# A change to a kernel

A Trainium2 kernel in raw Bass. Each change is traced through the code before it is run; then its result is given, and at the end why.

## The inputs

The reference program's inputs, by name, type and shape:

~~~text
L0_attn_x: float32 [1, 4096, 512]
L0_attn_w_qkv: float32 [1536, 512]
L0_attn_w_out: float32 [512, 512]
L0_attn_w_c1: float32 [128, 512]
L0_attn_w_c2: float32 [1, 128]
L0_ffn_w_gate: int8 [512, 2048]
L0_ffn_w_up: int8 [512, 2048]
L0_ffn_w_down: int8 [2048, 512]
L0_ffn_s_gate: float32 [2048]
L0_ffn_s_up: float32 [2048]
L0_ffn_s_down: float32 [512]
~~~

## The kernel

This version passes the check below. Parts that the changes do not touch are left out, as marked.

~~~python
from contextlib import ExitStack
import concourse.bass as bass
from concourse import mybir
F32 = mybir.dt.float32
F16 = mybir.dt.float16
BF16 = mybir.dt.bfloat16
I32 = mybir.dt.int32
ALU = mybir.AluOpType
ACT = mybir.ActivationFunctionType
AX = mybir.AxisListType
P = 128
EMB = 512
HEADS = 16
HEAD_DIM = EMB // HEADS
HALF = HEAD_DIM // 2
WINDOW = 64
REACH = WINDOW + 32
INTER = 2048
EPS = 1e-5
SCALE = float(HEAD_DIM) ** -0.5
KC = EMB // P
TILE = 512
NB = TILE // P
HG = 4
NG = HEADS // HG
STEPS = NB * NG
# ... lines 27 to 31 left out
def done(kind, instruction, steps=1):
    instruction.then_inc(kind[0], steps)
def wait(kind, eng, tile, n):
    sem, per_tile = kind
    value = tile * per_tile + (n + 1)
    if isinstance(value, int) and value <= 0:
        return
    eng.wait_ge(sem, value)
def free_view(ap, dims, offset=0):
    return bass.AP(ap.tensor, ap.offset + offset, [list(ap.ap[0])] + [list(d) for d in dims])
def build(nc, x, xT, w_qkvT, w_outT, w_gate, w_up, w_down, s_gate, s_up, s_down, rope, mask_mid, mask_first, unit,
          out):
    I8 = mybir.dt.int8
    w_gate, w_up, w_down = (w.bitcast(I8) for w in (w_gate, w_up, w_down))
    S = x.shape[0]
    NT = S // TILE
    ctx = ExitStack()
    with ctx:
        def sb(name, shape, dt):
            return ctx.enter_context(nc.sbuf_tensor(name, shape, dt))
        def sem(name):
            return ctx.enter_context(nc.semaphore(name))
        wqkv = sb("wqkv", [P, KC, 3 * EMB], F32)
        w_sums = sb("w_sums", [P, 3, KC // 2, EMB], F32)
        wout = sb("wout", [P, KC, EMB], F32)
        wg = sb("wg", [P, KC, INTER], F16)
        wu = sb("wu", [P, KC, INTER], F16)
# ... lines 59 to 82 left out
        v_own = sb("v_own", [P, NB, HEADS, 2, HEAD_DIM], F16)
        v_cross = sb("v_cross", [P, NB + 1, HEADS, 2, HEAD_DIM], F16)
        probs = sb("probs", [P, 2, HG, P], F32)
        row_sum = sb("row_sum", [P, 2, HG], F32)
        v_ratio = sb("v_ratio", [P, 2], F32)
        v_scale = sb("v_scale", [P, 2], F32)
# ... lines 89 to 93 left out
        ffn_tmp = sb("ffn_tmp", [P, 2, TILE], F32)
# ... lines 95 to 106 left out
        x_rows = qkT[:, 0:2, :, :].rearrange("p s h c -> p (s h c)").bitcast(F32).rearrange("p (b n) -> p b n", b=NB)
# ... lines 108 to 114 left out
        o_rows = v_own[:, :, :, :, :].rearrange("p b h z d -> p (b h z d)").bitcast(F32)\
# ... lines 116 to 128 left out
        rope_other = [fuse32[:, i * EMB:(i + 1) * EMB] for i in range(4)]
        wd32 = wd[:, :, :].rearrange("p s n -> p (s n)").bitcast(F32)
        first_rope_other = [wd32[:, (NB + i) * EMB:(NB + i + 1) * EMB] for i in range(4)]
        bank = [ctx.enter_context(nc.psum_tensor(f"bank{i}", [P, 512], F32)) for i in range(8)]
        bank32 = [b[:, :] for b in bank]
        S_BANKS, O_BANK = (4, 6, 5), 7
# ... lines 135 to 139 left out
        DOWN_BANKS = (5, 7)
        FIRST_PARTS = (2, 2, 1, 1)
# ... lines 142 to 147 stand in the diff
        qk_done = ev("qk_done", NB)
        first_product = ev("first_product", 2)
        second_product = ev("second_product", 2)
        fifth_product = ev("fifth_product", 2)
        sixth_product = ev("sixth_product", 2)
        seventh_product = ev("seventh_product", 2)
        scores_done = ev("scores_done", STEPS)
        pv_done = ev("pv_done", STEPS)
        gate_done = ev("gate_done", STEPS)
        up_done = ev("up_done", STEPS)
# ... lines 158 to 162 left out
        proj_done = ev("proj_done", NB)
        v_high = ev("v_high", NB)
# ... lines 165 to 172 left out
        x_summed = ev("x_summed", 8)
# ... lines 174 to 189 stand in the diff
        rope_read = ev("rope_read", NB)
        rope_done = ev("rope_done", NB)
        qk_low = ev("qk_low", NB)
        first_qk_low = sem("first_qk_low")
# ... lines 194 to 197 left out
        fuse_low = ev("fuse_low", STEPS)
        sum_inverted = ev("sum_inverted", STEPS)
        probs_ready = ev("probs_ready", STEPS)
        probs_low = ev("probs_low", STEPS)
        v_low = ev("v_low", NB)
# ... lines 203 to 206 left out
        proj_read = ev("proj_read", NB)
# ... lines 208 to 224 left out
        passed = sem("passed")
# ... lines 226 to 231 left out
        wout_in, wffn_in, const_in, sdown_in = sem("wout_in"), sem("wffn_in"), sem("const_in"), sem("sdown_in")
# ... lines 233 to 261 left out
        def wait_xT(eng, a, j):
            if isinstance(a, int) and a == 0 and j < 2:
                for k in range(KC):
                    eng.wait_ge(first_xT_in[k], 16)
            else:
                wait(xT_in[j], eng, a - 1 if j < 2 else a, 15)
        def qk_banks(j, ffn):
            even, odd = (QK_BANKS if ffn else FIRST_QK_BANKS)[j]
# ... lines 270 to 279 stand in the diff
            flat = (ffn_tmp[:, :, :].rearrange("p a n -> p (a n)"), probs[:, :, :, :].rearrange("p a h c -> p (a h c)"))[i]
            return flat.rearrange("p (s k t) -> p s k t", s=4, k=KC // 2)
# ... lines 282 to 285 left out
        def w_quarters():
            low, high = slice(0, KC // 2), slice(KC // 2, KC)
# ... lines 288 to 301 stand in the diff
        V_FIRST, V_FIFTH, V_SIXTH, V_THIRD, V_SEVENTH, V_SECOND, V_FOURTH = range(7)
# ... lines 303 to 306 left out
        def added_o(i, s):
            if i == 0:
                return wg[:, s, SWAPPED:2 * SWAPPED].bitcast(F32).rearrange("p (k t) -> p k t", k=KC // 2)
            return x1T[:, 0, :, :].rearrange("p k t -> p (k t)").bitcast(F32)\
                .rearrange("p (s k t) -> p s k t", s=4, k=KC // 2)[:, s, :, :]
# ... lines 312 to 315 left out
        def added_out(n):
# ... lines 317 to 325 stand in the diff
            return bank32[FIRST_PROJ_BANKS[j]]
# ... lines 327 to 374 left out
        def _(sp):
# ... lines 376 to 396 left out
            def first_turn_qk(j):
# ... lines 398 to 400 left out
                for part in range(FIRST_PARTS[j]):
                    for z in range(2):
                        at = (z * HEADS + part * heads) * P
                        sp.dma_start_transpose(turned_block(z, j)[:, part * heads:(part + 1) * heads, :],
                                               split_flat[j % 2][:, at:at + heads * P]).then_inc(first_qkT_in[j][part], 16)
            def first_turn_one(j, z):
# ... lines 407 to 410 left out
                sp.sem_inc(passed, 1)
# ... lines 412 to 417 stand in the diff
                                 v_own[src, j, :, :, :].rearrange("p h z d -> p (h z d)")).then_inc(v_cross_in[j][0], 16)
            def load_rows(a, j):
                if j == 0:
                    wait(scores_done, sp, a, 2 * NG - 1)
                sp.dma_start(x_rows[:, j, :], x[bass.ds(a * TILE + j * P, P), :]).then_inc(rows_in, 16)
# ... lines 423 to 514 left out
        def _(pool):
# ... lines 516 to 531 left out
            def keep_x1(a, j, ffn):
# ... lines 533 to 538 left out
                pool.sem_inc(passed, 1)
                done(x1_moved, pool.tensor_copy(x1[:, j, :], rows_place(ffn)[:, j, :]))
            def sum_first_x(i):
                sums = x_sums(i)
                front_low, front_high, back_low, back_high = x_quarters(i)
                before_it = 4 * (1 - i)
# ... lines 545 to 581 stand in the diff
                last.then_inc(w_summed, 1)
            def add_out_weights(a, f, n):
                low_left, low_right, high_left, high_right = out_quarters()
                if n == 0:
                    wait(up_done, pool, f, 3)
# ... lines 587 to 611 left out
            def reload_columns(a):
                wait(proj_done, pool, a, NB - 1)
                pool.sem_inc(passed, 1)
# ... lines 615 to 626 stand in the diff
                    last = pool.tensor_tensor(*low_operands(j, i, ffn), ALU.subtract)
# ... lines 628 to 640 left out
            def first():
# ... lines 642 to 656 left out
                for i in range(FIRST_TURNED):
# ... lines 658 to 672 stand in the diff
                for j in range(2, NB):
                    keep_x1(a, j, ffn)
            def body(t, attn, ffn, more, loads=False):
# ... lines 676 to 679 left out
                for s in range(STEPS):
                    if attn and s:
# ... lines 682 to 689 stand in the diff
                        add_front_o(a, f, s - 11)
                    if loads and s in (6, 8, 10, 12):
                        if s == 6:
                            wait(qk_low, pool, 0, NB - 1)
                            pool.sem_inc(passed, 1)
                            wait(pv_done, pool, 0, STEPS - 1)
# ... lines 696 to 701 left out
                if attn:
                    for j in range(NB):
# ... lines 704 to 711 stand in the diff
# ... lines 712 to 724 left out
        def _(pe):
            def product(dst, pairs, onto=False):
                for i, (lhsT, rhs) in enumerate(pairs):
                    last = pe.matmul(dst, lhsT, rhs, start=(i == 0 and not onto), stop=(i == len(pairs) - 1),
                                     skip_group_check=onto)
                return last
            def quarter(dst, lhsT, rhs, onto=False):
                return product(dst, [(lhsT[:, k, :], rhs[:, k, :]) for k in range(KC // 2)], onto)
# ... lines 733 to 766 left out
            def pair_second(a, i):
                front_low, front_high, back_low, back_high = x_quarters(i)
                low_even, odd_less_even, high_even, high_odd = w_quarters()
                done(second_product, quarter(pair_banks(i)[0], front_high, high_even))
# ... lines 771 to 783 stand in the diff
                done(qk_done, quarter(pair_banks(i)[1], x_sums(i)[:, 3, :, :], high_odd, True))
# ... lines 785 to 791 stand in the diff
                wait(*((proj_read, pe, a - 1, NB - 1) if i == 0 else (down_read, pe, a - 2, NB - 1)))
                pair_first(a, i)
                wait(x_summed, pe, a - 1, 7)
# ... lines 795 to 800 left out
            def values_first(a, i):
                front_low, front_high, back_low, back_high = x_quarters(i)
                low_left, right_less_left, high_left, high_right = v_quarters()
                wait(rope_read, pe, a, i)
                done(v_product[i], quarter(v_places(i)[3], front_low, low_left))
# ... lines 806 to 823 stand in the diff
                done(v_product[i], quarter(v_places(i)[0], front_high, high_left))
            def values_fourth(a, i):
# ... lines 826 to 835 stand in the diff
                values_seventh(a, 0)
                values_sixth(a, 1)
                values_second(a, 0)
                values_fourth(a, 0)
                values_third(a, 1)
                values_seventh(a, 1)
                scores(a, 0, True)
                scores(a, 1, True)
                values_second(a, 1)
                values_fourth(a, 1)
# ... lines 846 to 913 left out
            def project_o(a, j, ffn):
# ... lines 915 to 917 left out
                wait(*((rope_read, pe, a, NB - 1), (probs_ready, pe, a, STEPS - 1), (probs_ready, pe, a, STEPS - 3),
# ... lines 919 to 945 stand in the diff
                done(xmax_spread, pe.matmul(bank32[0][:, 0:P], free_view(next_max[:, :], [[0, P]]), unit_rows[:, :],
# ... lines 947 to 975 left out
            def first():
# ... lines 977 to 1027 left out
                wait(x_summed, pe, a, 3)
                pe.wait_ge(w_summed, 3)
                pair_fifth(a + 1, 1)
                pair_sixth(a + 1, 1)
# ... lines 1032 to 1037 stand in the diff
                    project_values(a)
                for s in range(STEPS):
# ... lines 1040 to 1047 left out
                    if s == 0:
                        pe.wait_ge(wffn_in, 2 * 16)
                        for half in range(2):
# ... lines 1051 to 1058 stand in the diff
                        wait(v_added, pe, a - 1, 2 * s + 1)
                    elif s == 1:
                        wait(proj_read, pe, f, 3)
# ... lines 1062 to 1083 left out
                        spread_maximum(a)
# ... lines 1085 to 1090 stand in the diff
            def copy(dst, src, scale=1.0):
                return act.activation(dst, src, ACT.Copy, scale=scale)
# ... lines 1093 to 1101 left out
            def split_high(a, j, ffn, parts=range(4)):
                wait(rope_done, act, a, j)
                if j >= 2:
                    wait_qkT(act, a, j - 2)
                for i in parts:
                    z, odd = i // 2, i % 2
                    src = free_view(rope_place(j, ffn)[2 * odd], [[HALF, HEADS], [0, 2], [1, HALF]], z * EMB // 2)
                    twice = slice(0, 2) if z == 0 else slice(0, 4, 2)
                    done(qk_high, copy(qk_split[j % 2][:, z, :, twice, odd * HALF:(odd + 1) * HALF], src))
            def keep_v(a, j, ffn):
# ... lines 1112 to 1118 stand in the diff
                wait(v_done, act, a, j)
                done(v_high, copy(v_own[:, j, :, 0, :], v_bank(j).rearrange("p (h d) -> p h d", h=HEADS),
                                  v_scale[:, 1:2]))
            def keep_value_product(a, i, dst, src, n):
                wait(v_product[i], act, a - 1, n)
                done(v_products_kept[i], copy(dst, src, v_scale[:, 1:2]))
# ... lines 1125 to 1137 stand in the diff
                copy(v_cross[0:WINDOW, 0, :, :, :].rearrange("p h z d -> p (h z d)"),
# ... lines 1139 to 1142 left out
            def keep_fifth(a, i):
                wait(fifth_product, act, a - 1, turn_of(i))
                done(products_kept, copy(kept_products(i)[1], pair_banks(i)[1]))
            def keep_sixth(a, i):
                wait(sixth_product, act, a - 1, turn_of(i))
                done(products_kept, copy(kept_products(i)[2], pair_banks(i)[2]))
# ... lines 1149 to 1165 stand in the diff
                wait(bias_done, act, a, s)
# ... lines 1167 to 1217 left out
            def body(t, attn, ffn, more):
                a, f = t, t - 1
                if attn:
                    keep_values_first(a, 0)
# ... lines 1222 to 1235 stand in the diff
                    exponentials(a, 1, ffn)
                for s in range(STEPS):
                    if attn and s >= 2 and s % 2 == 0:
                        keep_probs_high(a, s - 1, ffn)
                    if attn and s >= 2:
# ... lines 1241 to 1246 stand in the diff
                    if attn and s == 0:
# ... lines 1248 to 1250 left out
                    if s:
# ... lines 1252 to 1267 stand in the diff
                    if more and j == 2:
# ... lines 1269 to 1297 left out
        def _(dve):
# ... lines 1299 to 1349 left out
            def add_back_o(a, n):
# ... lines 1351 to 1360 left out
                else:
# ... lines 1362 to 1405 stand in the diff
                                                      in0=v_bank(j).rearrange("p (h d) -> p h d", h=HEADS),
# ... lines 1407 to 1466 left out
            def start_x1(a, j, ffn):
                wait(proj_read, dve, a, j)
                moments(ln1_chain, a, 3 * j, rows_place(ffn)[:, j, :], j % 2)
# ... lines 1470 to 1530 left out
            def sum_x(a, f):
                wait(fuse_low, dve, f, STEPS - 1)
                wait(probs_low, dve, a - 1, STEPS - 1)
# ... lines 1534 to 1551 stand in the diff
                    wait(xmax_spread, dve, a - 1, 0)
# ... lines 1553 to 1667 left out
            def front(t, more, attn=True):
# ... lines 1669 to 1688 left out
                swiglu(f, STEPS - 1)
# ... lines 1690 to 1712 stand in the diff
# ... lines 1713 to 1833 left out
    row, column = np.arange(WINDOW)[:, None], np.arange(P)[None, :]
# ... lines 1835 to 1861 left out
~~~

## The check

Each version is built for the chip and then run in the instruction-level simulator with its race detector on. The run must end, and the outputs must be finite and agree with the reference within bounds. A version can fail by a data race, a semaphore race, a deadlock, NaN or inf, wrong values, a read of memory that it has not written, or a refusal by the build. The simulator fills memory that was never written with NaN and refuses most reads of bytes that still belong to an earlier tile.

## Change 1, to the kernel above

~~~diff
--- before.py
+++ after.py
@@ -142,6 +142,7 @@
         LAST_HALVES = (slice(0, 3 * EMB // 4), slice(3 * EMB // 4, EMB))
         STORED_HALVES = (slice(0, EMB // 2), slice(EMB // 2, EMB))
         LAST_BANKS = (6, 7)
+        kept_v_weights = nc.dram_tensor("kept_v_weights", (P, NB - 1, HEADS * HEAD_DIM), F32, kind="Internal").ap()
         def ev(name, per_tile):
             return sem(name), per_tile
         v_done = ev("v_done", NB)
@@ -174,16 +175,17 @@
         v_product = [ev(f"v_product{i}", 7) for i in range(2)]
         v_products_kept = [ev(f"v_products_kept{i}", 4) for i in range(2)]
         v_added = ev("v_added", NB)
-        v_weights_added = ev("v_weights_added", 3)
+        v_weights_added = sem("v_weights_added")
+        v_weights_kept = sem("v_weights_kept")
+        v_weights_in = ev("v_weights_in", 16)
         v_weights_lessened = sem("v_weights_lessened")
         o_product = ev("o_product", 12)
-        o_products_kept = ev("o_products_kept", 8)
-        o_summed = ev("o_summed", 8)
+        o_first_kept = ev("o_first_kept", 2)
+        o_summed = ev("o_summed", 16)
         front_o_added = ev("front_o_added", 4)
         back_o_added = ev("back_o_added", 4)
         out_weights_added = ev("out_weights_added", 4)
         columns_in = ev("columns_in", 32)
-        late_columns_in = ev("late_columns_in", 32)
         w_summed = sem("w_summed")
         k_carried = ev("k_carried", 1)
         tables_scaled = ev("tables_scaled", 1)
@@ -270,10 +272,12 @@
             return bank32[even], bank32[odd]
         def pair_banks(i):
             return qk_banks(2 * i, True) + qk_banks(2 * i + 1, True)
-        def late_rows(n):
-            return wg[:, n, LATE:].bitcast(F32)
+        def v_rows(j):
+            if j == NB - 1:
+                return v_cross[:, NB, :, :, :].rearrange("p h z d -> p (h z d)").bitcast(F32)
+            return ffn_tmp[:, 0, :] if j == 1 else y[:, j // 2, :]
         def kept_products(i):
-            return rope_other if i == 0 else [late_rows(n) for n in range(KC)]
+            return rope_other if i == 0 else [o_rows[:, n, :] for n in range(NB)]
         def turn_of(i):
             return i - 1
         def x_sums(i):
@@ -288,14 +292,13 @@
             even, odd = slice(0, EMB), slice(EMB, 2 * EMB)
             return wqkv[:, low, even], wqkv[:, low, odd], wqkv[:, high, even], wqkv[:, high, odd]
         HALF_EMB = EMB // 2
-        LATE = INTER // 2
         SWAPPED = 4 * P
         def v_quarters():
             low, high = slice(0, KC // 2), slice(KC // 2, KC)
             left, right = slice(2 * EMB, 2 * EMB + HALF_EMB), slice(2 * EMB + HALF_EMB, 3 * EMB)
             return wqkv[:, low, left], wqkv[:, low, right], wqkv[:, high, left], wqkv[:, high, right]
         def added_v_weights(n):
-            return wu[:, n, LATE:].bitcast(F32).rearrange("p (k t) -> p k t", k=KC // 2)
+            return v_cross[:, 1 + n, :, :, :].rearrange("p h z d -> p (h z d)").bitcast(F32)                .rearrange("p (k t) -> p k t", k=KC // 2)
         def v_places(i):
             front, back = bank32[2 * i], bank32[2 * i + 1]
             return front[:, 0:HALF_EMB], front[:, HALF_EMB:], back[:, 0:HALF_EMB], back[:, HALF_EMB:]
@@ -317,9 +320,26 @@
             home = (wg, wu)[n // 2]
             return home[:, n % 2 * (KC // 2):(n % 2 + 1) * (KC // 2), 0:SWAPPED].bitcast(F32)
         def o_places(i):
-            outer, inner = bank32[2 * i], bank32[2 * i + 1]
-            return outer[:, 0:HALF_EMB], outer[:, HALF_EMB:], inner[:, 0:HALF_EMB], inner[:, HALF_EMB:]
-        O_FIRST, O_SEVENTH, O_SIXTH, O_FOURTH, O_FIFTH, O_THIRD = range(6)
+            return tuple(bank32[b][:, 0:HALF_EMB] for b in ((0, 1, 4, 6), (2, 3, 4, 6))[i])
+        def o_kept_products(i):
+            flat = (ffn_tmp[:, :, :].rearrange("p a n -> p (a n)"), probs[:, :, :, :].rearrange("p a h c -> p (a h c)"))
+            first, third, fourth, second = [flat[part == 3 if i == 0 else part != 3][:, at * HALF_EMB:(at + 1) * HALF_EMB]
+                                            for part, at in enumerate(((0, 1, 2, 0), (1, 2, 3, 3))[i])]
+            return first, second, third, fourth
+        def o_kept_rows(i):
+            first, second, third, fourth = o_kept_products(i)
+            return (free_view(first, [[2 * HALF_EMB, 2], [1, HALF_EMB]]), free_view(third, [[HALF_EMB, 2], [1, HALF_EMB]]))
+        SUM_BACK_RIGHT = (0, 0)
+        SUM_FRONT_LEFT = (1, 4)
+        SUM_SECOND = (2, 1)
+        SUM_THIRD = (3, 3)
+        SUM_FOURTH = (4, 2)
+        SUM_BACK = (5, 5)
+        SUM_BACK_LEFT = (6, 6)
+        SUM_FRONT = (7, 7)
+        def wait_o_sum(eng, a, i, place):
+            wait(o_summed, eng, a - 1, 8 * i + place[i])
+        O_FIRST, O_SEVENTH, O_SECOND, O_SIXTH, O_FIFTH, O_FOURTH = range(6)
         def v_bank(j):
             return bank32[FIRST_V_BANKS[j]]
         def proj_bank(j):
@@ -412,6 +432,11 @@
                 sp.dma_start_transpose(turned_block(z, j), split_flat[j % 2][:, z * HEADS * P:(z + 1) * HEADS * P])\
                     .then_inc(first_qkT_in[j][0], 16)
             def cross_v(a, j):
+                if j == 0 and not (isinstance(a, int) and a == 0):
+                    wait(v_product[1], sp, a - 1, V_FOURTH)
+                    sp.sem_inc(passed, 1)
+                    sp.wait_ge(v_weights_kept, 3 * 16)
+                    sp.sem_inc(passed, 1)
                 wait(v_low, sp, a, j)
                 for src, dst, b in ((slice(0, WINDOW), slice(WINDOW, P), j), (slice(WINDOW, P), slice(0, WINDOW), j + 1)):
                     sp.dma_start(v_cross[dst, b, :, :, :].rearrange("p h z d -> p (h z d)"),
@@ -545,37 +570,41 @@
                 wait(probs_low, pool, 0, STEPS - 1)
                 for j in (2 * i, 2 * i + 1):
                     wait_xT(pool, 1, j)
-                pool.tensor_tensor(sums[:, 0, :, :], back_low, back_high, ALU.add).then_inc(x_summed[0], 1)
-                pool.tensor_tensor(sums[:, 2, :, :], front_low, back_low, ALU.subtract).then_inc(x_summed[0], 1)
+                pool.tensor_tensor(sums[:, 1, :, :], back_low, back_high, ALU.add).then_inc(x_summed[0], 1)
+                pool.tensor_tensor(sums[:, 0, :, :], front_low, back_low, ALU.subtract).then_inc(x_summed[0], 1)
                 pool.wait_ge(x_summed[0], before_it + 1)
-                pool.tensor_tensor(sums[:, 1, :, :], sums[:, 0, :, :], front_low, ALU.subtract).then_inc(x_summed[0], 1)
+                pool.tensor_tensor(sums[:, 2, :, :], sums[:, 1, :, :], front_low, ALU.subtract).then_inc(x_summed[0], 1)
                 pool.wait_ge(x_summed[0], before_it + 3)
-                pool.tensor_tensor(sums[:, 3, :, :], front_high, sums[:, 1, :, :], ALU.subtract).then_inc(x_summed[0], 1)
+                pool.tensor_tensor(sums[:, 3, :, :], front_high, sums[:, 2, :, :], ALU.subtract).then_inc(x_summed[0], 1)
             def lessen_v_weights():
                 low_left, low_right, high_left, high_right = v_quarters()
                 wait(v_done, pool, 0, NB - 1)
                 pool.tensor_tensor(low_right, low_right, low_left, ALU.subtract).then_inc(v_weights_lessened, 1)
-            def add_v_weights(a, f):
+            def add_v_weights():
                 low_left, right_less_left, high_left, high_right = v_quarters()
                 second, third, fourth = (added_v_weights(n) for n in range(3))
-                if isinstance(a, int) and a == 1:
-                    pool.wait_ge(v_weights_lessened, 1)
-                else:
-                    wait(up_done, pool, f, STEPS - 1)
-                done(v_weights_added, pool.tensor_tensor(second, high_right, right_less_left, ALU.subtract))
-                wait(v_weights_added, pool, a - 1, 0)
-                done(v_weights_added, pool.tensor_tensor(fourth, high_left, second, ALU.subtract))
-                done(v_weights_added, pool.tensor_tensor(third, second, low_left, ALU.subtract))
+                wait(pv_done, pool, 0, STEPS - 1)
+                pool.wait_ge(v_weights_lessened, 1)
+                pool.tensor_tensor(second, high_right, right_less_left, ALU.subtract).then_inc(v_weights_added, 1)
+                pool.wait_ge(v_weights_added, 1)
+                pool.tensor_tensor(fourth, high_left, second, ALU.subtract).then_inc(v_weights_added, 1)
+                pool.tensor_tensor(third, second, low_left, ALU.subtract).then_inc(v_weights_in[0], 16)
+            def keep_v_weights():
+                pool.wait_ge(v_weights_added, 2)
+                pool.sem_inc(passed, 1)
+                pool.wait_ge(v_weights_in[0], 16)
+                for n in range(3):
+                    pool.dma_start(kept_v_weights[:, n], added_v_weights(n)).then_inc(v_weights_kept, 16)
             def sum_w(step):
                 low_even, low_odd, high_even, high_odd = w_quarters()
                 if step == 0:
-                    last = pool.tensor_tensor(w_sums[:, 1, :, :], high_odd, low_odd, ALU.subtract)
+                    last = pool.tensor_tensor(w_sums[:, 2, :, :], high_odd, low_odd, ALU.subtract)
                 elif step == 1:
                     pool.wait_ge(w_summed, 1)
-                    last = pool.tensor_tensor(w_sums[:, 0, :, :], w_sums[:, 1, :, :], low_even, ALU.add)
+                    last = pool.tensor_tensor(w_sums[:, 1, :, :], w_sums[:, 2, :, :], low_even, ALU.add)
                 elif step == 2:
                     pool.wait_ge(w_summed, 2)
-                    last = pool.tensor_tensor(w_sums[:, 2, :, :], high_even, w_sums[:, 0, :, :], ALU.subtract)
+                    last = pool.tensor_tensor(w_sums[:, 0, :, :], high_even, w_sums[:, 1, :, :], ALU.subtract)
                 else:
                     wait(qk_done, pool, 1, 1)
                     last = pool.tensor_tensor(low_odd, low_odd, low_even, ALU.subtract)
@@ -615,12 +644,6 @@
                 for src, dst, columns in ((w_gate, wg, slice(0, 2 * SWAPPED)), (w_up, wu, slice(0, SWAPPED))):
                     done(columns_in, pool.dma_start(dst[:, :, columns],
                                                     src.rearrange("(k p) n -> p k n", p=P)[:, :, columns]), 16)
-            def reload_late_columns(a, f, attn):
-                wait(*((v_low, pool, a, NB - 1) if attn else (proj_read, pool, f, NB - 1)))
-                pool.sem_inc(passed, 1)
-                for src, dst in ((w_gate, wg), (w_up, wu)):
-                    done(late_columns_in, pool.dma_start(dst[:, :, LATE:],
-                                                         src.rearrange("(k p) n -> p k n", p=P)[:, :, LATE:]), 16)
             def split_low(a, j, ffn, parts=range(4)):
                 for i in parts:
                     wait(qk_high, pool, a, 4 * j + i)
@@ -658,15 +681,15 @@
                     pool.wait_ge(first_probsT_in[i], 16 * STEPS // FIRST_TURNED)
                 wait(pv_done, pool, a, STEPS - 5)
                 for src, dst in ((w_gate, wg), (w_up, wu)):
-                    pool.dma_start(dst[:, :, 0:LATE], src.rearrange("(k p) n -> p k n", p=P)[:, :, 0:LATE])\
-                        .then_inc(wffn_in, 16)
+                    pool.dma_start(dst[:, :, :], src.rearrange("(k p) n -> p k n", p=P)).then_inc(wffn_in, 16)
                 sum_w(3)
                 sum_first_x(0)
                 split_low(a + 1, 0, True, range(2))
                 invert_deviation1(a, 2)
                 split_low(a + 1, 0, True, range(2, 4))
                 lessen_v_weights()
-                add_v_weights(a + 1, None)
+                add_v_weights()
+                keep_v_weights()
                 for j in range(2):
                     keep_x1(a, j, ffn)
                 invert_deviation1(a, 3)
@@ -682,8 +705,6 @@
                         split_probs(a, s - 1, ffn)
                     if s:
                         split_fuse(f, s - 1)
-                    if s == 2:
-                        reload_late_columns(a, f, attn)
                     if attn and 5 <= s < 9:
                         add_out_weights(a, f, s - 5)
                     if attn and 11 <= s < 15:
@@ -704,8 +725,6 @@
                         invert_deviation1(a, j)
                         if j == 1:
                             reload_columns(a)
-                if more:
-                    add_v_weights(a + 1, f)
                 for j in range(NB):
                     i = 2 + j % 2
                     wait(ln2_chain, pool, f, 4 * j + 3)
@@ -771,13 +790,13 @@
             def pair_fifth(a, i):
                 low_even, odd_less_even, high_even, high_odd = w_quarters()
                 pe.wait_ge(w_summed, 4)
-                done(fifth_product, quarter(pair_banks(i)[1], x_sums(i)[:, 0, :, :], odd_less_even))
+                done(fifth_product, quarter(pair_banks(i)[1], x_sums(i)[:, 1, :, :], odd_less_even))
             def pair_sixth(a, i):
                 wait(products_kept, pe, a - 1, 4 * turn_of(i))
-                done(sixth_product, quarter(pair_banks(i)[2], x_sums(i)[:, 1, :, :], w_sums[:, 0, :, :], True))
+                done(sixth_product, quarter(pair_banks(i)[2], x_sums(i)[:, 2, :, :], w_sums[:, 1, :, :], True))
             def pair_seventh(a, i):
                 wait(products_kept, pe, a - 1, 4 * turn_of(i) + 2)
-                done(seventh_product, quarter(pair_banks(i)[2], x_sums(i)[:, 2, :, :], w_sums[:, 1, :, :], True))
+                done(seventh_product, quarter(pair_banks(i)[2], x_sums(i)[:, 0, :, :], w_sums[:, 2, :, :], True))
             def pair_third(a, i):
                 low_even, odd_less_even, high_even, high_odd = w_quarters()
                 wait(products_kept, pe, a - 1, 4 * turn_of(i) + 1)
@@ -785,7 +804,7 @@
             def pair_fourth(a, i):
                 front_low, front_high, back_low, back_high = x_quarters(i)
                 wait(products_kept, pe, a - 1, 4 * turn_of(i) + 3)
-                done(qk_done, quarter(pair_banks(i)[2], back_high, w_sums[:, 2, :, :], True))
+                done(qk_done, quarter(pair_banks(i)[2], back_high, w_sums[:, 0, :, :], True))
             def project_pair(a, i):
                 for j in (2 * i, 2 * i + 1):
                     wait_xT(pe, a, j)
@@ -806,18 +825,19 @@
             def values_fifth(a, i):
                 low_left, right_less_left, high_left, high_right = v_quarters()
                 wait(x_summed, pe, a - 1, 7)
-                wait(v_weights_added, pe, a - 1, 2)
-                done(v_product[i], quarter(v_places(i)[1], x_sums(i)[:, 0, :, :], right_less_left))
+                pe.wait_ge(v_weights_lessened, 1)
+                done(v_product[i], quarter(v_places(i)[1], x_sums(i)[:, 1, :, :], right_less_left))
             def values_sixth(a, i):
                 wait(v_products_kept[i], pe, a - 1, 0)
-                done(v_product[i], quarter(v_places(i)[3], x_sums(i)[:, 1, :, :], added_v_weights(0), True))
+                wait(v_weights_in, pe, a - 1, 15)
+                done(v_product[i], quarter(v_places(i)[3], x_sums(i)[:, 2, :, :], added_v_weights(0), True))
             def values_third(a, i):
                 low_left, right_less_left, high_left, high_right = v_quarters()
                 wait(v_products_kept[i], pe, a - 1, 1)
                 done(v_product[i], quarter(v_places(i)[1], x_sums(i)[:, 3, :, :], high_right, True))
             def values_seventh(a, i):
                 wait(v_products_kept[i], pe, a - 1, 2)
-                done(v_product[i], quarter(v_places(i)[3], x_sums(i)[:, 2, :, :], added_v_weights(1), True))
+                done(v_product[i], quarter(v_places(i)[3], x_sums(i)[:, 0, :, :], added_v_weights(1), True))
             def values_second(a, i):
                 front_low, front_high, back_low, back_high = x_quarters(i)
                 low_left, right_less_left, high_left, high_right = v_quarters()
@@ -826,10 +846,11 @@
                 front_low, front_high, back_low, back_high = x_quarters(i)
                 wait(v_products_kept[i], pe, a - 1, 3)
                 done(v_product[i], quarter(v_places(i)[2], back_high, added_v_weights(2)))
-            def project_values(a):
+            def begin_values(a):
                 values_first(a, 0)
                 values_fifth(a, 0)
                 values_first(a, 1)
+            def project_values(a):
                 values_sixth(a, 0)
                 values_third(a, 0)
                 values_fifth(a, 1)
@@ -919,27 +940,34 @@
                        (probs_ready, pe, a, STEPS - 2))[j])
                 done(proj_done, product(proj_bank(j), [(o_rows[:, j, k * P:(k + 1) * P], wout[:, k, :]) for k in range(KC)]))
             def project_o_pair(a, i):
-                second, chain, third, other = o_places(i)
+                front_left, front_right, back_left, back_right = o_places(i)
                 front_low, front_high, back_low, back_high = o_quarters(i)
                 low_left, low_right, high_left, high_right = out_quarters()
                 added = front_o_added if i == 0 else back_o_added
+                def quarter(dst, lhsT, rhs):
+                    return product(dst, [(lhsT[:, k, :], rhs[:, k, :]) for k in range(KC // 2)])
                 wait(fused, pe, a - 1, STEPS - 2 + i)
                 wait(o_kept, pe, a, 4 * i + 1)
-                done(o_product, quarter(chain, front_low, low_left))
+                done(o_product, quarter(front_left, front_low, low_left))
                 wait(added, pe, a - 1, 1 - i)
+                if i == 0:
+                    wait(probs_ready, pe, a, STEPS - 1)
+                else:
+                    wait_o_sum(pe, a, 0, SUM_THIRD)
                 wait(out_weights_added, pe, a - 1, 3)
-                done(o_product, quarter(other, added_o(i, 2), added_out(2)))
+                done(o_product, quarter(back_right, added_o(i, 2), added_out(2)))
+                wait(o_first_kept, pe, a - 1, i)
+                done(o_product, quarter(front_left, front_high, high_left))
                 wait(added, pe, a - 1, 2)
-                wait(o_products_kept, pe, a - 1, 4 * i)
-                done(o_product, quarter(chain, added_o(i, 1), added_out(1), True))
-                wait(o_products_kept, pe, a - 1, 4 * i + 1)
-                done(o_product, quarter(other, back_high, added_out(3), True))
-                wait(o_products_kept, pe, a - 1, 4 * i + 2)
-                done(o_product, quarter(chain, added_o(i, 0), added_out(0), True))
+                if i:
+                    wait_o_sum(pe, a, 0, SUM_BACK_LEFT)
+                done(o_product, quarter(back_left, added_o(i, 1), added_out(1)))
+                done(o_product, quarter(front_right, added_o(i, 0), added_out(0)))
+                wait_o_sum(pe, a, i, SUM_SECOND)
+                done(o_product, quarter(back_left, back_high, added_out(3)))
                 wait(added, pe, a - 1, 3)
-                done(o_product, quarter(third, added_o(i, 3), high_right))
-                wait(o_products_kept, pe, a - 1, 4 * i + 3)
-                done(proj_done, quarter(second, front_high, high_left), 2)
+                wait_o_sum(pe, a, i, SUM_FOURTH)
+                done(proj_done, quarter(front_right, added_o(i, 3), high_right), 2)
             def spread_maximum(a):
                 wait(xmax_found, pe, a - 1, 0)
                 wait(proj_read, pe, a, 1)
@@ -1032,6 +1060,7 @@
                 pair_third(a + 1, 1)
                 pair_seventh(a + 1, 1)
                 pair_fourth(a + 1, 1)
+                begin_values(a + 1)
             def body(t, attn, ffn, more):
                 a, f = t, t - 1
                 if attn:
@@ -1051,8 +1080,6 @@
                             wait_x1T(pe, f, half)
                     if s == 0:
                         wait(columns_in, pe, f - 1, 31)
-                    if s == STEPS // 2:
-                        wait(late_columns_in, pe, f, 31)
                     if s >= 2:
                         wait(gated, pe, f, s - 2)
                     elif attn:
@@ -1085,6 +1112,7 @@
                 if more:
                     for i in range(2):
                         project_pair(a + 1, i)
+                    begin_values(a + 1)
             bodies(pe, first, body)
         @block.scalar
         def _(act):
@@ -1112,7 +1140,7 @@
                 if ffn:
                     wait(proj_done, act, a - 1, j)
                     wait(v_added, act, a - 1, j)
-                    done(v_high, copy(v_own[:, j, :, 0, :], late_rows(j).rearrange("p (h d) -> p h d", h=HEADS)))
+                    done(v_high, copy(v_own[:, j, :, 0, :], v_rows(j).rearrange("p (h d) -> p h d", h=HEADS)))
                     return
                 if j == 0:
                     act.wait_ge(v_setup, V_SETUP_STEPS)
@@ -1125,13 +1153,13 @@
             def keep_values_first(a, i):
                 if i == 0:
                     wait(pair_summed, act, a - 1, 3 * turn_of(1) + 2)
-                keep_value_product(a, i, late_rows(2 * i)[:, 0:HALF_EMB], v_places(i)[3], V_FIRST)
+                keep_value_product(a, i, v_rows(2 * i)[:, 0:HALF_EMB], v_places(i)[3], V_FIRST)
             def keep_values_fifth(a, i):
-                keep_value_product(a, i, late_rows(2 * i + 1)[:, HALF_EMB:], v_places(i)[1], V_FIFTH)
+                keep_value_product(a, i, v_rows(2 * i + 1)[:, HALF_EMB:], v_places(i)[1], V_FIFTH)
             def keep_values_sixth(a, i):
-                keep_value_product(a, i, late_rows(2 * i)[:, HALF_EMB:], v_places(i)[3], V_SIXTH)
+                keep_value_product(a, i, v_rows(2 * i)[:, HALF_EMB:], v_places(i)[3], V_SIXTH)
             def keep_values_seventh(a, i):
-                keep_value_product(a, i, late_rows(2 * i + 1)[:, 0:HALF_EMB], v_places(i)[3], V_SEVENTH)
+                keep_value_product(a, i, v_rows(2 * i + 1)[:, 0:HALF_EMB], v_places(i)[3], V_SEVENTH)
             def carry_v(a):
                 wait(scale_chain, act, a - 1, 7)
                 wait_v_cross(act, a - 1, NB - 1)
@@ -1149,17 +1177,16 @@
             def keep_seventh(a, i):
                 wait(seventh_product, act, a - 1, turn_of(i))
                 done(products_kept, copy(kept_products(i)[3], pair_banks(i)[2]))
-            def keep_o_product(a, i, dst, src, n):
-                wait(o_product, act, a - 1, 6 * i + n)
-                done(o_products_kept, copy(dst, src))
+            def load_v_weights(a):
+                wait(pv_done, act, a, STEPS - 1)
+                act.sem_inc(passed, 1)
+                act.wait_ge(v_weights_kept, 3 * 16)
+                done(v_weights_in, act.dma_start(v_cross[:, 1:NB, :, :, :].rearrange("p b h z d -> p b (h z d)").bitcast(F32),
+                                                 kept_v_weights), 16)
             def keep_o_first(a, i):
-                keep_o_product(a, i, late_rows(2 * i)[:, 0:HALF_EMB], o_places(i)[1], O_FIRST)
-            def keep_o_seventh(a, i):
-                keep_o_product(a, i, late_rows(2 * i)[:, HALF_EMB:], o_places(i)[3], O_SEVENTH)
-            def keep_o_sixth(a, i):
-                keep_o_product(a, i, late_rows(2 * i + 1)[:, HALF_EMB:], o_places(i)[1], O_SIXTH)
-            def keep_o_fifth(a, i):
-                keep_o_product(a, i, late_rows(2 * i + 1)[:, 0:HALF_EMB], o_places(i)[1], O_FIFTH)
+                wait(o_product, act, a - 1, 6 * i + O_FIRST)
+                wait(*((probs_low, act, a, STEPS - 2) if i else (fuse_low, act, a - 1, STEPS - 2)))
+                done(o_first_kept, copy(o_kept_products(i)[0], o_places(i)[0]))
             def squares(dst, src, unused):
                 act.activation(unused, src, ACT.Square, accum_out=dst).then_inc(v_setup, 1)
             def exponentials(a, s, ffn):
@@ -1222,14 +1249,14 @@
                     keep_values_fifth(a, 0)
                     keep_values_first(a, 1)
                     keep_values_sixth(a, 0)
-                    split_high(a, 2, ffn)
                     keep_values_fifth(a, 1)
                     keep_values_seventh(a, 0)
                     keep_values_sixth(a, 1)
+                    split_high(a, 2, ffn)
+                    keep_values_seventh(a, 1)
                     split_high(a, 3, ffn)
                     keep_v(a, 0, ffn)
                     keep_v(a, 1, ffn)
-                    keep_values_seventh(a, 1)
                     exponentials(a, 0, ffn)
                     keep_v(a, 2, ffn)
                     keep_v(a, NB - 1, ffn)
@@ -1241,6 +1268,8 @@
                         exponentials(a, s, ffn)
                     if attn and s >= 2 and s % 2:
                         keep_probs_high(a, s - 1, ffn)
+                    if attn and s == 0:
+                        wait(v_low, act, a, 1)
                     gate_tanh(f, s)
                     if attn and s - 1 in SPLIT_AT:
                         wait_qkT(act, a, 2 + SPLIT_AT.index(s - 1))
@@ -1252,16 +1281,12 @@
                         keep_fuse_high(f, s - 1)
                 if attn:
                     keep_probs_high(a, STEPS - 1, ffn)
-                    keep_o_first(a, 0)
                 keep_fuse_high(f, STEPS - 1)
                 if attn:
-                    keep_o_seventh(a, 0)
-                    keep_o_sixth(a, 0)
-                    keep_o_fifth(a, 0)
-                    keep_o_first(a, 1)
-                    keep_o_seventh(a, 1)
-                    keep_o_sixth(a, 1)
-                    keep_o_fifth(a, 1)
+                    for i in range(2):
+                        keep_o_first(a, i)
+                    if more:
+                        load_v_weights(a)
                     for j in range(NB):
                         split_x1_high(a, j, ffn)
                 for j in range(NB):
@@ -1362,44 +1387,63 @@
                     wait(back_o_added, dve, a - 1, 2)
                     last = dve.tensor_tensor(added_o(1, 3), front_high, added_o(1, 1), ALU.subtract)
                 done(back_o_added, last)
+            def sum_o_second(a, i):
+                first, second, third, fourth = o_kept_products(i)
+                wait(o_first_kept, dve, a - 1, i)
+                wait(*((fuse_low, dve, a - 1, STEPS - 1) if i else (probs_low, dve, a, STEPS - 2)))
+                wait(o_product, dve, a - 1, 6 * i + O_SIXTH)
+                done(o_summed, dve.tensor_tensor(second, o_places(i)[2], first, ALU.add))
+            def sum_o_third(a, i):
+                first, second, third, fourth = o_kept_products(i)
+                wait_o_sum(dve, a, i, SUM_SECOND)
+                if i:
+                    wait(probs_low, dve, a, STEPS - 1)
+                done(o_summed, dve.tensor_tensor(third, o_places(i)[3], second, ALU.add))
+            def sum_o_fourth(a, i):
+                first, second, third, fourth = o_kept_products(i)
+                wait(*((probs_low, dve, a, STEPS - 1) if i else (fuse_low, dve, a - 1, STEPS - 1)))
+                wait(o_product, dve, a - 1, 6 * i + O_FIFTH)
+                wait_o_sum(dve, a, i, SUM_SECOND)
+                done(o_summed, dve.tensor_tensor(fourth, o_places(i)[1], second, ALU.add))
             def add_to_rows(rows, values):
                 return dve.scalar_tensor_tensor(out=rows, in0=values, scalar=v_scale[:, 0:1], in1=rows,
                                                 op0=ALU.mult, op1=ALU.add)
-            def outer_rows(i):
-                return free_view(x_rows[:, 2 * i, :], [[EMB + HALF_EMB, 2], [1, HALF_EMB]])
-            def inner_rows(i):
-                return free_view(x_rows[:, 2 * i, :], [[1, EMB]], HALF_EMB)
-            def in_halves(row):
-                return row.rearrange("p (z n) -> p z n", z=2)
-            def add_outer_kept(a, i):
+            def add_back_right(a, i):
                 if i == 0:
                     dve.wait_ge(rows_in, a * 16 * NB)
-                wait(o_products_kept, dve, a - 1, 4 * i + 1)
-                done(o_summed, add_to_rows(outer_rows(i), in_halves(late_rows(2 * i))))
-            def add_inner_kept(a, i):
-                wait(o_products_kept, dve, a - 1, 4 * i + 3)
-                done(o_summed, add_to_rows(inner_rows(i), late_rows(2 * i + 1)))
-            def add_outer(a, i):
+                wait(o_product, dve, a - 1, 6 * i + O_SEVENTH)
+                done(o_summed, add_to_rows(x_rows[:, 2 * i + 1, HALF_EMB:], o_places(i)[3]))
+            def add_front_left(a, i):
+                wait(o_product, dve, a - 1, 6 * i + O_SECOND)
+                done(o_summed, add_to_rows(x_rows[:, 2 * i, 0:HALF_EMB], o_places(i)[0]))
+            def add_back(a, i):
+                wait_o_sum(dve, a, i, SUM_THIRD)
+                wait_o_sum(dve, a, i, SUM_FOURTH)
+                rows = x_rows[:, 2 * i + 1, :].rearrange("p (z n) -> p z n", z=2)
+                done(o_summed, add_to_rows(rows, o_kept_rows(i)[1]))
+            def add_back_left(a, i):
+                wait(o_product, dve, a - 1, 6 * i + O_FOURTH)
+                wait_o_sum(dve, a, i, SUM_BACK)
+                done(o_summed, add_to_rows(x_rows[:, 2 * i + 1, 0:HALF_EMB], o_places(i)[2]))
+            def add_front(a, i):
+                wait_o_sum(dve, a, i, SUM_FRONT_LEFT)
+                wait_o_sum(dve, a, i, SUM_FOURTH)
+                rows = x_rows[:, 2 * i, :].rearrange("p (z n) -> p z n", z=2)
+                done(o_summed, add_to_rows(rows, o_kept_rows(i)[0]))
+            def add_front_right(a, i):
                 wait(proj_done, dve, a, 2 * i + 1)
-                wait(o_summed, dve, a - 1, 4 * i)
-                done(o_summed, add_to_rows(outer_rows(i), in_halves(bank32[2 * i])))
-            def add_inner(a, i):
-                wait(o_product, dve, a - 1, 6 * i + O_THIRD)
-                wait(o_summed, dve, a - 1, 4 * i + 1)
-                done(o_summed, add_to_rows(inner_rows(i), bank32[2 * i + 1]))
-            def proj_added(a, i):
-                wait(o_summed, dve, a - 1, 4 * i + 3)
-                dve.sem_inc(proj_read[0], 2)
+                wait_o_sum(dve, a, i, SUM_FRONT)
+                done(proj_read, add_to_rows(x_rows[:, 2 * i, HALF_EMB:], o_places(i)[1]), 2)
             def add_v(a, j):
                 i, back = j // 2, j % 2
                 wait(v_products_kept[i], dve, a - 1, 2 + back)
                 wait(v_product[i], dve, a - 1, V_FOURTH if back else V_SECOND)
-                done(v_added, dve.scalar_tensor_tensor(out=late_rows(j), in0=bank32[j], scalar=v_scale[:, 1:2],
-                                                       in1=late_rows(j), op0=ALU.mult, op1=ALU.add))
+                done(v_added, dve.scalar_tensor_tensor(out=v_rows(j), in0=bank32[j], scalar=v_scale[:, 1:2],
+                                                       in1=v_rows(j), op0=ALU.mult, op1=ALU.add))
             def split_v(a, j, ffn):
                 wait(v_high, dve, a, j)
                 if ffn:
-                    done(v_low, dve.tensor_tensor(v_own[:, j, :, 1, :], late_rows(j).rearrange("p (h d) -> p h d", h=HEADS),
+                    done(v_low, dve.tensor_tensor(v_own[:, j, :, 1, :], v_rows(j).rearrange("p (h d) -> p h d", h=HEADS),
                                                   v_own[:, j, :, 0, :], ALU.subtract))
                     return
                 done(v_low, dve.scalar_tensor_tensor(out=v_own[:, j, :, 1, :],
@@ -1534,18 +1578,18 @@
                 n = 8 * (a - 1)
                 for i in range(2):
                     front_low, front_high, back_low, back_high = x_quarters(i)
-                    done(x_summed, dve.tensor_tensor(x_sums(i)[:, 0, :, :], back_low, back_high, ALU.add))
+                    done(x_summed, dve.tensor_tensor(x_sums(i)[:, 1, :, :], back_low, back_high, ALU.add))
                 for i in range(2):
                     front_low, front_high, back_low, back_high = x_quarters(i)
                     dve.wait_ge(x_summed[0], n + i + 1)
-                    done(x_summed, dve.tensor_tensor(x_sums(i)[:, 1, :, :], x_sums(i)[:, 0, :, :], front_low, ALU.subtract))
+                    done(x_summed, dve.tensor_tensor(x_sums(i)[:, 2, :, :], x_sums(i)[:, 1, :, :], front_low, ALU.subtract))
                 for i in range(2):
                     front_low, front_high, back_low, back_high = x_quarters(i)
-                    done(x_summed, dve.tensor_tensor(x_sums(i)[:, 2, :, :], front_low, back_low, ALU.subtract))
+                    done(x_summed, dve.tensor_tensor(x_sums(i)[:, 0, :, :], front_low, back_low, ALU.subtract))
                 for i in range(2):
                     front_low, front_high, back_low, back_high = x_quarters(i)
                     dve.wait_ge(x_summed[0], n + i + 3)
-                    done(x_summed, dve.tensor_tensor(x_sums(i)[:, 3, :, :], front_high, x_sums(i)[:, 1, :, :], ALU.subtract))
+                    done(x_summed, dve.tensor_tensor(x_sums(i)[:, 3, :, :], front_high, x_sums(i)[:, 2, :, :], ALU.subtract))
             def next_scales(a, ffn):
                 big, bits = power[:, 0:1], power[:, 0:1].bitcast(I32)
                 if ffn:
@@ -1690,23 +1734,31 @@
                 if attn:
                     keep_o(a, STEPS // 2 - 2)
                     add_back_o(a, 0)
-                    add_outer_kept(a, 0)
-                    add_inner_kept(a, 0)
-                    add_inner(a, 0)
-                    add_outer(a, 0)
-                    proj_added(a, 0)
+                    add_back_right(a, 0)
+                    add_front_left(a, 0)
+                    sum_o_second(a, 0)
+                    sum_o_third(a, 0)
+                    sum_o_fourth(a, 0)
+                    add_back(a, 0)
+                    add_back_left(a, 0)
+                    add_front(a, 0)
+                    add_front_right(a, 0)
                     keep_o(a, STEPS // 2 - 1)
                     add_back_o(a, 1)
                     add_back_o(a, 2)
+                    add_back_right(a, 1)
+                    start_x1(a, 0, ffn)
+                    sum_o_second(a, 1)
                     add_back_o(a, 3)
-                    start_x1(a, 0, ffn)
-                    add_outer_kept(a, 1)
+                    sum_o_fourth(a, 1)
+                    sum_o_third(a, 1)
+                    add_front_left(a, 1)
                     start_x1(a, 1, ffn)
                     finish_x1(a, 0, ffn)
-                    add_inner_kept(a, 1)
-                    add_inner(a, 1)
-                    add_outer(a, 1)
-                    proj_added(a, 1)
+                    add_back(a, 1)
+                    add_back_left(a, 1)
+                    add_front(a, 1)
+                    add_front_right(a, 1)
                     start_x1(a, 2, ffn)
                     finish_x1(a, 1, ffn)
                     split_x1(a, 0, ffn)
~~~

### Trace

1. Hunks in order.
   - New DRAM tensor `kept_v_weights` (128, 3, 512) F32.
   - Semaphores: `v_weights_kept`, `v_weights_in` and `o_first_kept` are new. `o_summed` goes to 16 a tile. The late-column semaphore goes.
   - `v_rows` (y, ffn_tmp, v_cross block 4) replaces `late_rows`. `kept_products(1)` moves to `o_rows`. `added_v_weights` moves to v_cross blocks 1..3.
   - `o_places` now takes banks (0,1,4,6) and (2,3,4,6), half of each. `o_kept_products` lies in ffn_tmp and probs.
   - SP `cross_v` gains two waits. Pool renumbers sums, saves weights and loads wg/wu whole.
   - PE gets renumbered operands, `begin_values` moved earlier, and a new order in `project_o_pair`.
   - ACT gets moved copies, `load_v_weights` and a wait at s == 0. DVE gets new projection sums.

2. Renumbering. Old x_sums slots 0,1,2 become 1,2,0. Readers: fifth takes 1, sixth 2, seventh 0, and slot 3 is unchanged. In w_sums the old 1,0,2 become 2,1,0; sixth reads 1, seventh 2, fourth 0. The waits count increments, and the order of increments is unchanged on Pool and DVE. The values agree.

3. Does `v_rows(1)` destroy live sums? x_sums(0) is all of ffn_tmp, 1024 floats in four slots of 256. `keep_values_fifth(a, 0)` writes floats 256..511, slot 1, after V_FIFTH, whose matmul reads slot 1. `keep_values_seventh(a, 0)` writes 0..255, slot 0, after V_SEVENTH, which reads slot 0. Slots 2 and 3 are untouched. The renumbering serves exactly this. Later `gate_tanh(f, 0)` may reuse ffn_tmp; the added `wait(v_low, act, a, 1)` puts it after `split_v` of row 1. `keep_v(a, 1, ffn)` stands earlier on ACT, so that wait has its producer's input.

4. v_cross as weight storage. A block is 16·2·32 F16 = 512 F32, viewed as 2 × 256. Tile 0: Pool waits `pv_done` 16 before writing blocks 1..3. It adds second, waits 1, then adds fourth and third; the third adds 16 to `v_weights_in`. `keep_v_weights` waits 2 and 16, then issues three DMAs, giving 48. For a = 1 PE waits 0·16+16 = 16. After tile 1, ACT waits `pv_done` and 48, and its DMA brings 32; PE for a = 2 waits 32. No wait of 16 can be met by the ACT DMA, since that comes after PV of tile 1.

5. Overwriting those weights: `cross_v(a, 0)` waits `v_product[1]`, V_FOURTH, the last PE read of them, then 48 for the saving DMAs. Blocks for j > 0 follow on SP. Block 4 holds `v_rows(3)`; the DMA into it is `cross_v(a, 3)`, behind `v_low` of 3. The carry's position is left out. It reads the preceding tile's block 4, so it must precede `keep_values_fifth(a, 1)`; no printed line contradicts that.

6. Could the new SP wait close a cycle? V_FOURTH of pair 1 needs `keep_values_seventh(a, 1)`, which stands behind `split_high(a, 2, ffn)` and its `wait_qkT(act, a, 0)`. Before the change `keep_v(a, 0)`, hence `v_low` of 0, already stood behind both split_high calls, so `cross_v(a, 0)` already needed those turns issued first. The PE sequence up to fourth(1) needs scores 0 and 1 only. No cycle appears.

7. The DMA `pool.dma_start(kept_v_weights[:, n], added_v_weights(n))` has destination [128, 512] and source [128, 2, 256]. The element counts are equal and both are contiguous per partition. Whether the builder wants equal ranks is not printed; this is a residual build risk. The reload matches exactly, [128, 3, 512] on both sides, without a cast on ACT's queue.

8. Projection algebra. first = P1, second = P6+P1, third = P7+second, fourth = P5+second. Front rows get P2 and P3 plus (first, fourth); back rows get P4 and P7 plus (third, fourth). Views: i = 0 first at 0, stride 512 floats reaches slot 2, fourth; third at 1 with stride 256 reaches slot 2. i = 1: 1→3 and 2→3. All agree.

9. Places for those sums. i = 0: ffn_tmp slots 0,1,2, second in probs 0. i = 1: probs 1,2,3, second in ffn_tmp 3. No overlap. Half 0 of ffn_tmp needs fuse_low of 14, waited in `keep_o_first`. Half 1 needs 15, waited in `sum_o_fourth(0)` and `sum_o_second(1)`. For probs, 14 is waited by second(0) and first(1), and 15 by third(1) and fourth(1). Each closes. `sum_x` waits fuse_low of 15 and is not inside the printed projection hunk, so it falls after it.

10. Counters. DVE order for i = 0: back_right, front_left, second, third, fourth, back, back_left, front = 0..7. For i = 1: back_right 0, second 1, fourth 2, third 3, front_left 4, back 5, back_left 6, front 7. The SUM pairs name these. Eight per pair is 16 a tile. o_product is six per pair, in the enum's order.

11. Banks. Score step 15 uses S_BANKS[0] = 4, if steps cycle through the three; `probs_ready` 15 covers 4 and 6 for i = 0 in any case. For i = 1, bank 6 waits SUM_THIRD of 0, and bank 4 waits SUM_BACK_LEFT of 0. Bank 0/2 is rewritten after `o_first_kept`, bank 4 after SUM_SECOND, bank 1/3 after SUM_FOURTH. DOWN_BANKS are 5 and 7. The Trainium skill's page on PSUM makes accesses of two engines to the same bank and quadrant at once a collision, reads included; every pair here has a wait. Each quarter starts its own group, so `first_mm` clearing the bank loses nothing.

12. Read-modify-write on x_rows: the Trainium skill's VectorE page says same-engine program order does not make a read-after-write safe. `add_back` waits THIRD (beyond back_right), `add_back_left` waits BACK, `add_front` waits FRONT_LEFT and `add_front_right` waits FRONT. These close.

13. Progress for i = 1: `add_back_right(a, 1)` needs SEVENTH, which needs `back_o_added` 0 and SUM_THIRD of 0, both earlier on DVE. Second(1) needs SIXTH, behind `add_back_o(a, 2)`, also earlier. The third product needs `add_back_o(a, 3)` and SUM_FOURTH, both before `add_front_right`. No cycle.

14. `kept_products(1)` in o_rows: ACT writes after PE's pair products, which in the body follow project_o on PE. Reads by the pair sums end before `keep_v`, through `wait(pair_summed, act, a - 1, 3 * turn_of(1) + 2)`. In `first` the placing of project_o is left out.

15. `v_rows(0)` and `v_rows(2)` are y[:, 0] and y[:, 1]. `keep_values_first` waits only pair_summed and v_product. If y still feeds an output store of tile f, nothing printed orders that DMA with this copy. Writers and readers of y are all left out, so no failure can be shown.

16. The whole wg/wu load replaces half loads. The printed aliases of the late columns are gone, as are the waits on `late_columns_in`; `wffn_in` 32 covers both. Hidden first-tile aliases cannot be judged.

17. Weighing: sums, counters, banks and weight storage all close. The riskiest new access is the reuse of v_cross for weights, closed by `wait(v_product[1], sp, a - 1, V_FOURTH)` and the wait for 48. What remains is y against unseen stores (a race) and the rank mismatch (a refusal). The forecast is a pass.

Verdict before the run: it passes the check (chance of passing: 68 in 100).

### Result

The version passed the check. It also gave the right result on a Trainium2 chip.

## Why change 1 passed

A near version failed with a data race:

~~~text
RaceCondition: Single-core race (core 0)
WRITE(v_cross) without proper synchronization with prior op READ(v_cross) that updates v_weights_kept to 16, but this WRITE only waited on v_weights_kept >= 0. Both are SDMA packets (numbered per (queue, engine) ring, over the whole run, in the order their producers registered them): prior is packets on SWDGE queue 0 (qPoolDynamic) engines 0,1,2,3,4,5,6,7,8,9,10,11,12,13,14,15 (#2 on engine 0); current is packets on HWDGE queue of SP (qSPDynamicHW) engines 0,1,2,3,4,5,6,7,8,9,10,11,12,13,14,15 (#68 on engine 0): different DMA queues, and nothing but a waited semaphore orders packets across que [cut]
[cut]
~~~

From that version to this one:

~~~diff
--- before.py
+++ after.py
@@ -435,4 +435,6 @@
                 if j == 0 and not (isinstance(a, int) and a == 0):
                     wait(v_product[1], sp, a - 1, V_FOURTH)
+                    sp.sem_inc(passed, 1)
+                    sp.wait_ge(v_weights_kept, 3 * 16)
                     sp.sem_inc(passed, 1)
                 wait(v_low, sp, a, j)
~~~

The riskiest reuse is `v_cross` blocks 1 to 3. They hold the three added weight matrices that Pool builds in tile 0. `keep_v_weights` saves them with three `pool.dma_start(kept_v_weights[:, n], added_v_weights(n))`, and later `cross_v` writes the same blocks from SP. Two readers must finish first: the PE products, the last being V_FOURTH of pair 1, and the three saving DMAs.

The lines that hold are `wait(v_product[1], sp, a - 1, V_FOURTH)` and `sp.wait_ge(v_weights_kept, 3 * 16)`. Without the second, the near version raced. Its message names a WRITE of `v_cross` on SP's queue against a READ of `v_cross` on qPoolDynamic that raises `v_weights_kept`, while the write "only waited on v_weights_kept >= 0". The differing lines add the wait for 48 and a `passed` increment.

The PE wait cannot stand in for it: V_FOURTH shows that PE has read the weights, not that the DMAs have. The deciding rule is in the message, "nothing but a waited semaphore orders packets across" queues, and the Trainium skill's DMA page agrees that only the full completion count shows a DMA has finished. Three DMAs of 16 make 48, so a partial count cannot pass. That page's rules make the near version's race real on a chip too; there it is not run.

The trace in hindsight. Step 5 decided it: it named V_FOURTH for PE and 48 for the saving DMAs, the very wait whose lack fails the near version. The build doubt in step 7, a [128, 512] destination against a [128, 2, 256] source, is settled: the kernel built. Steps 5 (the carry's position), 14 (`project_o` in `first`), 15 (stores from `y`) and 16 (first-tile aliases) rested on left-out lines; the race detector found nothing there, and the chip run gave the right result.

To carry over. When a buffer's contents are saved by DMA and the buffer is then reused by a DMA on another queue, check that the reusing side waits for the full count of every saving DMA as well as for the compute engine's last read.
